# A change to a kernel

A Trainium2 kernel in raw Bass. Each change is traced through the code before it is run; then its result is given, and at the end why.

## The inputs

The reference program's inputs, by name, type and shape:

~~~text
x: float32 [32, 256, 2048]
ctx_4096: float32 [32, 256, 2048]
mask_Bx1x4096_ff1: float32 [32, 1, 2048]
L0_xattn_W_in: float32 [768, 256]
L0_xattn_b_in: float32 [768]
L0_xattn_W_out: float32 [256, 256]
L0_xattn_b_out: float32 [256]
~~~

## The kernel

This version passes the check below. Lines that stand in the diff are not repeated here, as marked.

~~~python
from contextlib import ExitStack
import concourse.bass as bass
from concourse import mybir
F32 = mybir.dt.float32
F32R = mybir.dt.float32r
BF16 = mybir.dt.bfloat16
ALU = mybir.AluOpType
ACT = mybir.ActivationFunctionType
AX_X = mybir.AxisListType.X
P = 128
BATCHES, C, T = 32, 256, 2048
HEADS, DH, CHUNK = 8, 32, 64
HALVES = C // P
ROWS = P // DH
BLOCK = 512
BLOCKS = T // BLOCK
TPB = BLOCK // P
UNIT = 256
# ... lines 19 to 27 stand in the diff
BIG = 2.0 ** 80
def attention_kernel(nc, x, ctx_in, mask, w_in_t, b_in, w_out_t, b_out, out):
    stack = ExitStack()
    with stack:
        def sb(name, shape, dt):
            return stack.enter_context(nc.sbuf_tensor(name, shape, dt))
        def banks(name, n):
            return stack.enter_context(nc.psum_tensor(name, [P, n, 512], F32))
        def sem(name):
            return stack.enter_context(nc.semaphore(name))
        ctx_raw = sb("ctx_raw", [P, BLOCKS, HALVES, BLOCK], F32)
        x_raw = sb("x_raw", [P, 2, HALVES, BLOCK], F32)
        mask_all = sb("mask_all", [P, BLOCKS, BLOCK], F32)
        y = sb("y", [P, HALVES, BLOCKS, BLOCK], F32)
        z = sb("z", [P, 2, HALVES, BLOCK], F32)
        w_hi = sb("w_hi", [P, HALVES, 3 * C], F32R)
        w_lo = sb("w_lo", [P, HALVES, 3 * C], F32R)
        wo_hi = sb("wo_hi", [P, HALVES, C], F32R)
        wo_lo = sb("wo_lo", [P, HALVES, C], F32R)
        b_cols = sb("b_cols", [P, 6], F32)
# ... lines 48 to 71 stand in the diff
        mean_var = sb("mean_var", [P, HALVES, 2], F32)
        var_eps = sb("var_eps", [P, HALVES], F32)
        rstd = sb("rstd", [P, HALVES], F32)
        shift = sb("shift", [P, HALVES], F32)
        w_raw = y[:, 0, :, :].rearrange("p a b -> p (a b)")[:, 0:HALVES * 3 * C].rearrange(
# ... lines 77 to 97 stand in the diff
        q_proj = sem("q_proj")
        k_proj = sem("k_proj")
        v_proj = sem("v_proj")
        out_proj = sem("out_proj")
        q_f_done = sem("q_f_done")
        k_f_done = sem("k_f_done")
        v_done = [sem("v_done0"), sem("v_done1")]
# ... lines 105 to 118 stand in the diff
        added = sem("added")
        stats_done = sem("stats_done")
        mean_done = sem("mean_done")
        rstd_done = sem("rstd_done")
        shift_done = sem("shift_done")
        z_done = sem("z_done")
        block = stack.enter_context(nc.Block())
        def count(B, per, n):
            return B * per + n
        def there(B, n, per):
            return not isinstance(B, int) or 0 <= per * B + n < per * BATCHES
        def unit_there(B, u):
            return there(B, u, UNITS)
        def block_there(B, n):
            return there(B, n, BLOCKS)
        def batch_there(B, n=0):
            return there(B, n, 1)
        def wait(eng, semaphore, value):
            if not (isinstance(value, int) and value <= 0):
                eng.wait_ge(semaphore, value)
        def stays(B):
            return isinstance(B, int) and B == BATCHES
        def normalised(B, j, f):
            return y[:, f, j, :] if stays(B) else z[:, j % 2, f, :]
        def batches(eng, steps):
            steps(-1)
# ... lines 145 to 151 stand in the diff
            steps(BATCHES)
        @block.sync
        def _(sp):
            sp.dma_start(w_raw, w_in_t.rearrange("(h p) n -> p h n", p=P)).then_inc(w_loaded, 16)
# ... lines 156 to 163 stand in the diff
                wait(sp, ctx_lo_done, count(B, 2 * BLOCKS, 2 * (j + 1)))
                sp.dma_start(ctx_raw[:, j, :, :],
                             ctx_in[bass.ds(B + 1, 1), :, j * BLOCK:(j + 1) * BLOCK].rearrange(
                                 "b (f p) t -> p (b f) t", p=P)).then_inc(ctx_loaded[j], 16)
            def load_mask(B, j, ahead):
                if not batch_there(B, ahead):
                    return
                wait(sp, y_done, count(B, 2 * BLOCKS, 2 * (j + 1) + 2 * BLOCKS * (ahead - 1)))
                sp.dma_start(mask_all[:, j, :],
                             mask[bass.ds(B + ahead, 1), :, j * BLOCK:(j + 1) * BLOCK].rearrange(
                                 "b a t -> (b a) t").broadcast_to([P, BLOCK])).then_inc(mask_loaded[j], 16)
            def load_x(B, j):
                if not block_there(B, j):
                    return
                wait(sp, added, count(B, 2 * BLOCKS, 2 * (j - 1)))
                sp.dma_start(x_raw[:, j % 2, :, :],
                             x[bass.ds(B, 1), :, j * BLOCK:(j + 1) * BLOCK].rearrange(
                                 "b (f p) t -> p (b f) t", p=P)).then_inc(x_loaded[j % 2], 16)
            def store(B, j, f):
                if not batch_there(B, -1):
                    return
                sp.wait_ge(z_done, count(B, 2 * BLOCKS, 2 * j + f + 1 - 2 * BLOCKS))
                sp.dma_start(out[bass.ds(B - 1, 1), f * P:(f + 1) * P, j * BLOCK:(j + 1) * BLOCK].rearrange(
                    "b p t -> (b p) t"), normalised(B, j, f)).then_inc(out_stored[j % 2][f], 16)
            def steps(B):
                load_ctx(B, 0)
                load_ctx(B, 1)
                load_mask(B, 2, 0)
                load_x(B, 0)
                load_ctx(B, 2)
                load_mask(B, 3, 0)
                load_x(B, 1)
                for f in range(HALVES):
                    store(B, 0, f)
                load_ctx(B, 3)
                load_x(B, 2)
                load_mask(B, 0, 1)
                for j in (1, 2):
                    for f in range(HALVES):
                        store(B, j, f)
                load_x(B, 3)
                load_mask(B, 1, 1)
                for f in range(HALVES):
                    store(B, 3, f)
            batches(sp, steps)
            for j in range(2):
                for f in range(HALVES):
# ... lines 211 to 224 stand in the diff
                    last = pe.matmul(o_bank[:, 1, f:f + 1], wo_raw[:, h, f * P:(f + 1) * P],
                                     b_cols[:, 4 + h:5 + h], start=(h == 0), stop=(h == 1))
            last.then_inc(pe_const, 1)
            def project_qk(B, n, f, proj, col):
                terms = [(w_hi, ctx_hi), (w_lo, ctx_hi), (w_hi, ctx_lo)]
                for a, (w, c) in enumerate(terms):
                    for h in range(HALVES):
                        last = pe.matmul(proj_bank[:, f, :], w[:, h, col + f * P:col + (f + 1) * P],
                                         c[:, n % 2, h, :], start=(a == 0 and h == 0), stop=(a == 2 and h == 1))
                last.then_inc(proj, 1)
            def project_q(B, n, f):
                if not block_there(B, n):
                    return
                if f == 0:
                    pe.wait_ge(ctx_hi_done, count(B, 2 * BLOCKS, 2 * (n + 1)))
                    pe.wait_ge(ctx_lo_done, count(B, 2 * BLOCKS, 2 * (n + 1)))
                if not isinstance(B, int) or BLOCKS * B + n >= 3:
                    pe.wait_ge(y_done, count(B, 2 * BLOCKS, 2 * (n - 3) + f + 1))
                elif BLOCKS * B + n >= 1:
                    pe.wait_ge(v_done[f], count(B, BLOCKS, n))
                project_qk(B, n, f, q_proj, 0)
            def project_k(B, n, f):
                if not block_there(B, n):
                    return
                pe.wait_ge(q_f_done, count(B, 2 * BLOCKS, 2 * n + f + 1))
                project_qk(B, n, f, k_proj, C)
            def project_v(B, n, f):
                if not block_there(B, n):
                    return
                pe.wait_ge(k_f_done, count(B, 2 * BLOCKS, 2 * n + f + 1))
                for t in range(2):
                    terms = [(ctx_hi, w_hi), (ctx_hi, w_lo), (ctx_lo, w_hi)]
                    for a, (c, w) in enumerate(terms):
                        for h in range(HALVES):
                            tok = (2 * f + t) * P
                            last = pe.matmul(proj_bank[:, f, t * C:(t + 1) * C], c[:, n % 2, h, tok:tok + P],
                                             w[:, h, 2 * C:3 * C], start=(a == 0 and h == 0),
                                             stop=(a == 2 and h == 1))
                last.then_inc(v_proj, 1)
            def project_out(B, m, f):
                if not block_there(B, m):
                    return
                if f == 0:
                    pe.wait_ge(o_lo_done, count(B, UNITS, UPB * (m + 1)))
                if block_there(B, m + 2):
                    pe.wait_ge(v_done[f], count(B, BLOCKS, m + 3))
                else:
                    pe.wait_ge(y_done, count(B, 2 * BLOCKS, 2 * (m - 1) + f + 1))
                terms = [(wo_hi, o_hi), (wo_lo, o_hi), (wo_hi, o_lo)]
                for a, (w, o) in enumerate(terms):
                    for h in range(HALVES):
# ... lines 276 to 306 stand in the diff
                if h == 0:
# ... lines 308 to 314 stand in the diff
                        "p (c k) -> p c k", k=CHUNK).unsqueeze(2)
                    pe.matmul(row_bank[half, r // 2, :], ones_row[r * DH:r * DH + 1, :],
                              masked.broadcast_to([1, CPU, HALVES, CHUNK]), start=True, stop=False,
                              skip_group_check=True)
                for c in range(CPU):
                    tokens = slice(h * UNIT + c * CHUNK, h * UNIT + (c + 1) * CHUNK)
                    for f in range(HALVES):
                        at = (c * HALVES + f) * CHUNK
                        for r in range(ROWS):
                            head = slice(r * DH, (r + 1) * DH)
                            half = slice((r % 2) * CHUNK, (r % 2 + 1) * CHUNK)
                            last = pe.matmul(row_bank[half, r // 2, at:at + CHUNK], q_f[head, j % 2, f, tokens],
# ... lines 327 to 390 stand in the diff
                if part == 0:
                    act.wait_ge(ctx_loaded[n % BLOCKS], count(B, 16, 16 * (n // BLOCKS + 1)))
                    wait(act, v_proj, count(B, 2 * BLOCKS, 2 * (n - 1)))
# ... lines 394 to 432 stand in the diff
                if not block_there(B, n):
                    return
                act.wait_ge(k_proj, count(B, 2 * BLOCKS, 2 * n + f + 1))
                act.activation(k_f[:, n % 2, f, :], proj_bank[:, f, :], ACT.Identity,
                               bias=b_cols[:, 2 + f:3 + f]).then_inc(k_f_done, 1)
            def values(B, n):
                if not block_there(B, n):
                    return
# ... lines 441 to 450 stand in the diff
                if not batch_there(B, -1):
                    return
                if j == 0 and f == 0:
                    act.wait_ge(rstd_done, B)
                    act.wait_ge(shift_done, count(B, 2, 0))
                if not stays(B):
                    wait(act, out_stored[j % 2][f], count(B, 32, 16 * (j // 2) - 32))
                act.activation(normalised(B, j, f), y[:, f, j, :], ACT.Identity, bias=shift[:, f:f + 1],
                               scale=rstd[:, f:f + 1]).then_inc(z_done, 1)
            def steps(B):
# ... lines 461 to 483 stand in the diff
        def _(pool):
            pool.memset(ident[:, :], 0.0).then_inc(pool_const, 1)
            pool.wait_ge(pool_const, 1)
            pool.affine_select(out=ident[:, :], in_=ident[:, :], compare_op=ALU.not_equal, fill=1.0, base=0,
# ... lines 488 to 505 stand in the diff
                pool.wait_ge(ctx_hi_done, count(B, 2 * BLOCKS, 2 * n + part + 1))
                tokens = slice(part * UNIT, (part + 1) * UNIT)
                pool.tensor_tensor(ctx_lo[:, n % 2, :, tokens], ctx_raw[:, n % BLOCKS, :, tokens],
                                   ctx_hi[:, n % 2, :, tokens].bitcast(F32), ALU.subtract).then_inc(ctx_lo_done, 1)
            def add_residual(B, m, f):
                if not block_there(B, m):
                    return
                pool.wait_ge(y_done, count(B, 2 * BLOCKS, 2 * m + f + 1))
                if f == 0:
                    pool.wait_ge(x_loaded[m % 2], count(B, 16 * BLOCKS // 2, 16 * (m // 2 + 1)))
                part = y[:, f, m % BLOCKS, :]
                pool.tensor_tensor(part, part, x_raw[:, m % 2, f, :], ALU.add).then_inc(added, 1)
            def reciprocal_std(B):
                if not batch_there(B, -1):
                    return
                pool.wait_ge(mean_done, count(B, 2, 0))
                pool.tensor_tensor(rstd[:, :], var_eps[:, :], minus_half[:, :], ALU.pow).then_inc(rstd_done, 1)
            def steps(B):
                for u in range(UNITS):
                    j, h = u // UPB, u % UPB
                    if u == 3:
                        reciprocal_std(B)
# ... lines 528 to 564 stand in the diff
                dve.wait_ge(mask_loaded[n % BLOCKS], count(B, 16, 16 * (n // BLOCKS + 1)))
# ... lines 566 to 600 stand in the diff
                    return
# ... lines 602 to 611 stand in the diff
                    return
                dve.wait_ge(out_proj, count(B, 2 * BLOCKS, 2 * m + f + 1))
                if f == 0:
                    dve.wait_ge(mask_loaded[m % BLOCKS], count(B, 16, 16 * (m // BLOCKS + 1)))
                wait(dve, z_done, count(B, 2 * BLOCKS, 2 * (m + 1 - BLOCKS) - 1 + f))
                dve.scalar_tensor_tensor(out=y[:, f, m % BLOCKS, :], in0=proj_bank[:, f, :],
                                         scalar=b_final[:, f:f + 1], in1=mask_all[:, m % BLOCKS, :],
                                         op0=ALU.add, op1=ALU.mult).then_inc(y_done, 1)
            def statistics(B, m):
                if not block_there(B, m):
                    return
                for f in range(HALVES):
                    dve.wait_ge(added, count(B, 2 * BLOCKS, 2 * m + f + 1))
                    dve.bn_stats(stats[:, f, m % BLOCKS, :], y[:, f, m % BLOCKS, :]).then_inc(stats_done, 1)
            def mean_and_variance(B):
                if not batch_there(B, -1):
                    return
                dve.wait_ge(stats_done, count(B, 2 * BLOCKS, 0))
                dve.tensor_copy(var_eps[:, :], stats[:, :, 0, 1])
                for f in range(HALVES):
                    last = dve.bn_aggr(mean_var[:, f, :], stats[:, f, :, :].rearrange("p j s -> p (j s)"))
                last.then_inc(mean_done, 1)
                dve.wait_ge(mean_done, count(B, 2, -1))
                dve.tensor_scalar(var_eps[:, :], mean_var[:, :, 1], EPS, None, ALU.add).then_inc(mean_done, 1)
            def mean_shift(B):
                if not batch_there(B, -1):
                    return
                dve.wait_ge(rstd_done, B)
                dve.tensor_tensor(shift[:, :], mean_var[:, :, 0], rstd[:, :], ALU.mult).then_inc(shift_done, 1)
                dve.wait_ge(shift_done, count(B, 2, -1))
                dve.tensor_scalar(shift[:, :], shift[:, :], -1.0, None, ALU.mult).then_inc(shift_done, 1)
# ... lines 643 to 650 stand in the diff
                        masked_keys(B, j + 1)
                        statistics(B, j - 2)
# ... lines 653 to 663 stand in the diff
    import concourse.bacc as bacc
    from concourse.bass_utils import run_bass_kernel_spmd
    arrays = {
        "x": np.ascontiguousarray(x),
        "ctx": np.ascontiguousarray(ctx_4096),
        "mask": np.ascontiguousarray(mask_Bx1x4096_ff1),
        "w_in_t": np.ascontiguousarray(np.asarray(L0_xattn_W_in).T),
        "b_in": np.ascontiguousarray(np.asarray(L0_xattn_b_in).reshape(-1, P).T),
        "w_out_t": np.ascontiguousarray(np.asarray(L0_xattn_W_out).T),
        "b_out": np.ascontiguousarray(np.asarray(L0_xattn_b_out).reshape(-1, P).T),
    }
    nc = bacc.Bacc("TRN2", target_bir_lowering=False, num_devices=1)
    args = [nc.dram_tensor(name, a.shape, mybir.dt.from_np(a.dtype), kind="ExternalInput").ap()
            for name, a in arrays.items()]
    out = nc.dram_tensor("out", (BATCHES, C, T), F32, kind="ExternalOutput").ap()
    attention_kernel(nc, *args, out)
    return run_bass_kernel_spmd(nc, [arrays], core_ids=[0]).results[0]["out"]
~~~

## The check

Each version is built for the chip and then run in the instruction-level simulator with its race detector on. The run must end, and the outputs must be finite and agree with the reference within bounds. A version can fail by a data race, a semaphore race, a deadlock, NaN or inf, wrong values, a read of memory that it has not written, or a refusal by the build. The simulator fills memory that was never written with NaN and refuses most reads of bytes that still belong to an earlier tile.

## Change 1, to the kernel above

~~~diff
--- before.py
+++ after.py
@@ -19,9 +19,7 @@
 UPB = BLOCK // UNIT
 UNITS = T // UNIT
 CPU = UNIT // CHUNK
-CHUNKS = T // CHUNK
-GROUPS = BATCHES * CHUNKS // P
-VCOLS = DH + 1
+CPB = BLOCK // CHUNK
 SLOTS = CPU * HALVES
 EPS = 1e-5
 SCALE = DH ** -0.5
@@ -48,24 +46,19 @@
         bo_cols = sb("bo_cols", [P, HALVES], F32)
         b_final = sb("b_final", [P, HALVES], F32)
         ident = sb("ident", [P, P], F32)
-        query_diag = sb("query_diag", [P, CHUNK], F32)
-        minus_same_half = sb("minus_same_half", [P, P], F32R)
         ones_row = sb("ones_row", [P, CHUNK], BF16)
-        neg_cols = sb("neg_cols", [P, BATCHES * CHUNKS], F32)
         minus_half = sb("minus_half", [P, HALVES], F32)
-        minus_f = sb("minus_f", [P, P], F32)
         ctx_hi = sb("ctx_hi", [P, 2, HALVES, BLOCK], F32R)
         ctx_lo = sb("ctx_lo", [P, 2, HALVES, BLOCK], F32R)
         q_f = sb("q_f", [P, 2, HALVES, BLOCK], F32)
         k_f = sb("k_f", [P, 2, HALVES, BLOCK], F32)
-        v_f = sb("v_f", [P, 2, UPB, CPU, ROWS, VCOLS], F32)
+        v_f = sb("v_f", [P, 2, CPB, P], F32)
         neg_rows = sb("neg_rows", [P, 2, BLOCK], BF16)
-        key_bias = sb("key_bias", [P, CHUNKS], F32)
-        row_max = sb("row_max", [P, 2, 2 * SLOTS], F32)
-        max_diag = sb("max_diag", [P, 2, 2, SLOTS, CHUNK], F32R)
-        prob = sb("prob", [P, 2, CPU, ROWS, CHUNK], F32)
-        recip = sb("recip", [P, 2, SLOTS], F32)
-        o_norm = sb("o_norm", [P, 2, C], F32)
+        row_max = sb("row_max", [P, 2 * SLOTS], F32)
+        prob = sb("prob", [P, 2, 2, SLOTS, CHUNK], F32)
+        sums = sb("sums", [P, 2 * SLOTS], F32)
+        recip = sb("recip", [P, 2, 2 * SLOTS], F32)
+        prob_t = sb("prob_t", [P, 2, 2, CPU, 2, CHUNK], F32)
         o_hi = sb("o_hi", [P, 2, HALVES, BLOCK], F32R)
         o_lo = sb("o_lo", [P, 2, HALVES, BLOCK], F32R)
         stats = sb("stats", [P, HALVES, BLOCKS, 6], F32)
@@ -77,21 +70,17 @@
             "p (h n) -> p h n", h=HALVES)
         wo_raw = y[:, 0, :, :].rearrange("p a b -> p (a b)")[:, HALVES * 3 * C:HALVES * 4 * C].rearrange(
             "p (h n) -> p h n", h=HALVES)
-        mask_groups = y[:, 1, 0, :].rearrange("p (a k) -> p a k", k=CHUNK)
-        mask_twice = y[:, 1, 1, :].rearrange("p (b k) -> p b k", k=CHUNK)
         proj_bank = banks("proj_bank", 2)
         row_bank = banks("row_bank", 2)
-        col_bank = banks("col_bank", 2)
+        turn_bank = banks("turn_bank", 2)
         o_bank = banks("o_bank", 2)
         w_loaded = sem("w_loaded")
-        groups_loaded = sem("groups_loaded")
         ctx_loaded = [sem(f"ctx_loaded{j}") for j in range(BLOCKS)]
         mask_loaded = [sem(f"mask_loaded{j}") for j in range(BLOCKS)]
         x_loaded = [sem(f"x_loaded{j}") for j in range(2)]
         out_stored = [[sem(f"out_stored{j}{f}") for f in range(HALVES)] for j in range(2)]
         pool_const = sem("pool_const")
         dve_const = sem("dve_const")
-        act_const = sem("act_const")
         pe_const = sem("pe_const")
         ctx_hi_done = sem("ctx_hi_done")
         ctx_lo_done = sem("ctx_lo_done")
@@ -105,14 +94,14 @@
         neg_done = sem("neg_done")
         rows_done = sem("rows_done")
         max_done = sem("max_done")
-        diag_done = sem("diag_done")
-        cols_done = sem("cols_done")
-        key_bias_done = sem("key_bias_done")
+        less_done = sem("less_done")
         exp_done = sem("exp_done")
-        pv_done = sem("pv_done")
+        sums_done = sem("sums_done")
         recip_done = sem("recip_done")
         norm_done = sem("norm_done")
         turned = sem("turned")
+        prob_t_done = sem("prob_t_done")
+        pv_done = sem("pv_done")
         o_hi_done = sem("o_hi_done")
         o_lo_done = sem("o_lo_done")
         y_done = sem("y_done")
@@ -145,7 +134,7 @@
             steps(0)
             steps(1)
             steps(2)
-            with eng.Fori(3, BATCHES - 4, 4) as B:
+            with nc.Fori(3, BATCHES - 4, 4, engines=[eng.engine], hint_back_edge=True) as B:
                 for ahead in range(4):
                     steps(B + ahead)
             steps(BATCHES - 1)
@@ -156,8 +145,6 @@
             sp.dma_start(wo_raw, w_out_t.rearrange("(h p) n -> p h n", p=P)).then_inc(w_loaded, 16)
             sp.dma_start(b_cols[:, :], b_in).then_inc(w_loaded, 16)
             sp.dma_start(bo_cols[:, :], b_out).then_inc(w_loaded, 16)
-            sp.dma_start(mask_groups, mask.rearrange("b a (c k) -> (b a c) k", k=CHUNK)
-                         .rearrange("(g p) k -> p g k", p=P)).then_inc(groups_loaded, 16)
             def load_ctx(B, j):
                 if not batch_there(B, 1):
                     return
@@ -211,14 +198,6 @@
                     sp.wait_ge(out_stored[j][f], 16 * BATCHES * BLOCKS // 2)
         @block.tensor
         def _(pe):
-            for a in range(GROUPS):
-                pe.wait_ge(dve_const, 2 + a)
-                if a >= 1:
-                    pe.wait_ge(act_const, a)
-                if a == 0:
-                    pe.wait_ge(pool_const, 2)
-                pe.transpose(o_bank[:, 0, 0:P], mask_twice[:, (a % 4) * 2:(a % 4) * 2 + 2, :],
-                             ident[:, :]).then_inc(pe_const, 1)
             pe.wait_ge(w_loaded, 64)
             for f in range(HALVES):
                 for h in range(HALVES):
@@ -276,31 +255,7 @@
                         last = pe.matmul(proj_bank[:, f, :], w[:, h, f * P:(f + 1) * P], o[:, m % 2, h, :],
                                          start=(a == 0 and h == 0), stop=(a == 2 and h == 1))
                 last.then_inc(out_proj, 1)
-            def scores_by_column(B, u):
-                if not unit_there(B, u):
-                    return
-                j, h = u // UPB, u % UPB
-                wait(pe, exp_done, count(B, UNITS, u))
-                for c in range(CPU):
-                    tokens = slice(h * UNIT + c * CHUNK, h * UNIT + (c + 1) * CHUNK)
-                    for f in range(HALVES):
-                        at = (c * HALVES + f) * CHUNK
-                        for r in range(ROWS):
-                            head = slice(r * DH, (r + 1) * DH)
-                            half = slice((r % 2) * CHUNK, (r % 2 + 1) * CHUNK)
-                            pe.matmul(col_bank[half, r // 2, at:at + CHUNK], k_f[head, j % 2, f, tokens],
-                                      q_f[head, j % 2, f, tokens], start=(c == 0 and f == 0), stop=False,
-                                      skip_group_check=True)
-            def subtract_max(B, u):
-                if not unit_there(B, u):
-                    return
-                pe.wait_ge(diag_done, count(B, UNITS, u + 1))
-                for b in range(2):
-                    last = pe.matmul(col_bank[:, b, :], minus_same_half[:, :],
-                                     max_diag[:, u % 2, b, :, :].rearrange("p a q -> p (a q)"),
-                                     start=False, stop=True, skip_group_check=True)
-                last.then_inc(cols_done, 1)
-            def scores_by_row(B, u):
+            def scores(B, u):
                 if not unit_there(B, u):
                     return
                 j, h = u // UPB, u % UPB
@@ -308,7 +263,7 @@
                     pe.wait_ge(neg_done, count(B, BLOCKS, j + 1))
                     pe.wait_ge(q_f_done, count(B, 2 * BLOCKS, 2 * (j + 1)))
                     pe.wait_ge(k_f_done, count(B, 2 * BLOCKS, 2 * (j + 1)))
-                wait(pe, max_done, count(B, UNITS, u))
+                wait(pe, less_done, count(B, UNITS, u))
                 for r in range(ROWS):
                     half = slice((r % 2) * CHUNK, (r % 2 + 1) * CHUNK)
                     masked = neg_rows[r * DH:r * DH + 1, j % 2, h * UNIT:(h + 1) * UNIT].rearrange(
@@ -327,64 +282,55 @@
                                              k_f[head, j % 2, f, tokens], start=False,
                                              stop=(c == CPU - 1 and f == 1), skip_group_check=True)
                 last.then_inc(rows_done, 1)
+            def turn(B, u):
+                if not unit_there(B, u):
+                    return
+                wait(pe, prob_t_done, count(B, UNITS, u))
+                pe.wait_ge(norm_done, count(B, UNITS, u + 1))
+                for b in range(2):
+                    for c in range(CPU):
+                        last = pe.transpose(turn_bank[:, b, c * P:(c + 1) * P],
+                                            prob[:, u % 2, b, c * HALVES:(c + 1) * HALVES, :].rearrange(
+                                                "p f k -> p (f k)"), ident[:, :])
+                last.then_inc(turned, 1)
             def probs_times_v(B, u):
                 if not unit_there(B, u):
                     return
                 j, h = u // UPB, u % UPB
-                pe.wait_ge(exp_done, count(B, UNITS, u + 1))
                 pe.wait_ge(v_done[h], count(B, BLOCKS, j + 1))
-                wait(pe, o_lo_done, count(B, UNITS, u))
-                pe.matmul(o_bank[0:CHUNK, 1, 0:1], prob[0:DH, u % 2, 0, 0, :], v_f[0:DH, j % 2, h, 0, 0, 0:1],
-                          start=True, stop=True, skip_group_check=True)
-                for t in range(2):
-                    for a in range(ROWS):
-                        for i in range(2):
-                            keys = slice(i * CHUNK, (i + 1) * CHUNK)
-                            for c in range(2):
-                                at = (t * ROWS + a) * VCOLS
-                                last = pe.matmul(o_bank[c * CHUNK:(c + 1) * CHUNK, i, at:at + VCOLS],
-                                                 prob[keys, u % 2, 2 * t + c, 2 * (a % 2) + a // 2, :],
-                                                 v_f[keys, j % 2, h, 2 * t + c, a, :],
-                                                 start=(t == 0 and a == 0), stop=(t == 1 and a == ROWS - 1),
-                                                 skip_group_check=True)
+                wait(pe, o_lo_done, count(B, UNITS, u - 1))
+                pe.wait_ge(prob_t_done, count(B, UNITS, u + 1))
+                for c in range(CPU):
+                    tokens = slice(h * UNIT + c * CHUNK, h * UNIT + (c + 1) * CHUNK)
+                    for r in range(ROWS):
+                        for f in range(HALVES):
+                            head = slice(r * DH, (r + 1) * DH)
+                            keys = slice(f * CHUNK, (f + 1) * CHUNK)
+                            last = pe.matmul(o_bank[head, f, tokens], v_f[keys, j % 2, h * CPU + c, head],
+                                             prob_t[keys, u % 2, r // 2, c, r % 2, :], start=True, stop=True,
+                                             skip_group_check=True)
                 last.then_inc(pv_done, 1)
-            def turn(B, u):
-                if not unit_there(B, u):
-                    return
-                pe.wait_ge(norm_done, count(B, UNITS, u + 1))
-                for t in range(2):
-                    for f in range(HALVES):
-                        at = (f * 2 + t) * P
-                        last = pe.transpose(o_bank[:, 0, at:at + P], o_norm[:, t, f * P:(f + 1) * P], ident[:, :])
-                last.then_inc(turned, 1)
-            pe.wait_ge(dve_const, GROUPS + 5)
-            pe.wait_ge(act_const, GROUPS)
-            pe.wait_ge(pool_const, 5)
+            pe.wait_ge(dve_const, 5)
+            pe.wait_ge(pool_const, 4)
             def steps(B):
                 for u in range(UNITS):
                     j, h = u // UPB, u % UPB
-                    scores_by_column(B, u)
-                    scores_by_row(B, u + 1)
-                    subtract_max(B, u)
-                    for f in range(HALVES):
-                        if h == 0:
-                            project_q(B, j + 1, f)
-                        else:
-                            project_v(B, j + 1, f)
-                    probs_times_v(B, u)
+                    scores(B, u + 1)
                     for f in range(HALVES):
                         if h == 0:
                             project_k(B, j + 1, f)
                         else:
                             project_out(B, j - 1, f)
                     turn(B, u)
+                    for f in range(HALVES):
+                        if h == 0:
+                            project_v(B, j + 1, f)
+                        else:
+                            project_q(B, j + 2, f)
+                    probs_times_v(B, u)
             batches(pe, steps)
         @block.scalar
         def _(act):
-            for a in range(GROUPS):
-                act.wait_ge(pe_const, a + 1)
-                act.activation(neg_cols[:, a * P:(a + 1) * P], o_bank[:, 0, 0:P], ACT.Copy,
-                               scale=SCALE).then_inc(act_const, 1)
             def split_ctx(B, n, part):
                 if not block_there(B, n):
                     return
@@ -394,39 +340,34 @@
                 tokens = slice(part * UNIT, (part + 1) * UNIT)
                 act.activation(ctx_hi[:, n % 2, :, tokens], ctx_raw[:, n % BLOCKS, :, tokens],
                                ACT.Copy).then_inc(ctx_hi_done, 1)
-            def biases(B):
-                if not batch_there(B):
-                    return
-                wait(act, exp_done, count(B, UNITS, 0))
-                act.activation(key_bias[:, :], neg_cols[:, bass.ds(B * CHUNKS, CHUNKS)],
-                               ACT.Copy).then_inc(key_bias_done, 1)
-                act.wait_ge(key_bias_done, count(B, 1, 1))
             def exponentials(B, u):
                 if not unit_there(B, u):
                     return
-                act.wait_ge(cols_done, count(B, UNITS, u + 1))
+                act.wait_ge(less_done, count(B, UNITS, u + 1))
+                part = prob[:, u % 2, :, :, :].rearrange("p b a k -> p (b a k)")
+                act.activation(part, part, ACT.Exp, scale=SCALE).then_inc(exp_done, 1)
+            def turned_probs(B, u):
+                if not unit_there(B, u):
+                    return
+                act.wait_ge(turned, count(B, UNITS, u + 1))
                 wait(act, pv_done, count(B, UNITS, u - 1))
-                for c in range(CPU):
-                    cols = slice(c * HALVES * CHUNK, (c + 1) * HALVES * CHUNK)
-                    last = act.activation(prob[:, u % 2, c, :, :].rearrange("p a q -> p (a q)").rearrange(
-                        "p (b n) -> p b n", b=2), col_bank[:, :, cols], ACT.Exp,
-                        bias=key_bias[:, CPU * u + c:CPU * u + c + 1], scale=SCALE)
-                last.then_inc(exp_done, 1)
+                act.activation(prob_t[:, u % 2, :, :, :, :].rearrange("p b c i q -> p (b c i q)"),
+                               turn_bank[:, :, :].rearrange("p b n -> p (b n)"),
+                               ACT.Copy).then_inc(prob_t_done, 1)
             def high_attention(B, u):
                 if not unit_there(B, u):
                     return
                 m, h = u // UPB, u % UPB
-                act.wait_ge(turned, count(B, UNITS, u + 1))
+                act.wait_ge(pv_done, count(B, UNITS, u + 1))
                 if h == 0:
                     wait(act, out_proj, count(B, 2 * BLOCKS, 2 * (m - 1)))
-                act.activation(o_hi[:, m % 2, :, h * UNIT:(h + 1) * UNIT],
-                               o_bank[:, 0, :].rearrange("p (f q) -> p f q", f=HALVES),
-                               ACT.Copy).then_inc(o_hi_done, 1)
+                tokens = slice(h * UNIT, (h + 1) * UNIT)
+                act.activation(o_hi[:, m % 2, :, tokens], o_bank[:, :, tokens], ACT.Copy).then_inc(o_hi_done, 1)
             def queries(B, n, f):
                 if not block_there(B, n):
                     return
                 act.wait_ge(q_proj, count(B, 2 * BLOCKS, 2 * n + f + 1))
-                wait(act, cols_done, count(B, UNITS, UPB * (n - 1)))
+                wait(act, rows_done, count(B, UNITS, UPB * (n - 1)))
                 act.activation(q_f[:, n % 2, f, :], proj_bank[:, f, :], ACT.Identity,
                                bias=b_cols[:, f:f + 1]).then_inc(q_f_done, 1)
             def keys(B, n, f):
@@ -441,10 +382,10 @@
                 act.wait_ge(v_proj, count(B, 2 * BLOCKS, 2 * n + 2))
                 wait(act, pv_done, count(B, UNITS, UPB * (n - 1)))
                 for c in range(2):
-                    for i in range(2):
+                    for f in range(HALVES):
                         src = proj_bank[c * CHUNK:(c + 1) * CHUNK, 1, :].rearrange(
-                            "p (t a i d) -> p t a i d", t=2, a=ROWS, i=2)[:, :, :, i, :]
-                        last = act.activation(v_f[i * CHUNK:(i + 1) * CHUNK, n % 2, 1, c:CPU:2, :, 0:DH], src,
+                            "p (t f d) -> p t f d", t=2, f=HALVES)[:, :, f, :]
+                        last = act.activation(v_f[f * CHUNK:(f + 1) * CHUNK, n % 2, CPU + c:CPB:2, :], src,
                                               ACT.Copy)
                 last.then_inc(v_done[1], 1)
             def normalise(B, j, f):
@@ -461,23 +402,25 @@
                 for u in range(UNITS):
                     j, h = u // UPB, u % UPB
                     high_attention(B, u - 1)
-                    if u == 0:
-                        biases(B)
-                    exponentials(B, u)
-                    split_ctx(B, j + 2, h)
                     if 3 <= u < 3 + BLOCKS:
                         normalise(B, u - 3, 0)
                     if h == 0:
-                        queries(B, j + 1, 0)
-                        queries(B, j + 1, 1)
+                        keys(B, j + 1, 0)
+                    exponentials(B, u + 1)
+                    if h == 0:
+                        keys(B, j + 1, 1)
+                    turned_probs(B, u)
+                    if h == 0:
+                        split_ctx(B, j + 2, 1)
                     else:
-                        values(B, j + 1)
+                        split_ctx(B, j + 3, 0)
                     if 3 <= u < 3 + BLOCKS:
                         normalise(B, u - 3, 1)
                     if h == 0:
-                        keys(B, j + 1, 0)
-                        keys(B, j + 1, 1)
-            act.wait_ge(act_const, GROUPS)
+                        values(B, j + 1)
+                    else:
+                        queries(B, j + 2, 0)
+                        queries(B, j + 2, 1)
             act.wait_ge(w_loaded, 64)
             batches(act, steps)
         @block.gpsimd
@@ -488,18 +431,15 @@
                                pattern=[[-1, P]], channel_multiplier=1).then_inc(pool_const, 1)
             pool.memset(minus_half[:, :], -0.5).then_inc(pool_const, 1)
             pool.memset(ones_row[:, :], 1.0).then_inc(pool_const, 1)
-            pool.memset(v_f[:, :, :, :, :, :], 1.0).then_inc(pool_const, 1)
-            pool.wait_ge(pool_const, 5)
-            pool.wait_ge(dve_const, GROUPS + 5)
-            def diagonal(B, u):
-                if not unit_there(B, u):
-                    return
-                pool.wait_ge(max_done, count(B, UNITS, u + 1))
-                wait(pool, cols_done, count(B, UNITS, u - 1))
-                pool.tensor_tensor(max_diag[:, u % 2, :, :, :].rearrange("p b a q -> p (b a) q"),
-                                   query_diag[:, :].unsqueeze(1).broadcast_to([P, 2 * SLOTS, CHUNK]),
-                                   row_max[:, u % 2, :].unsqueeze(2).broadcast_to([P, 2 * SLOTS, CHUNK]),
-                                   ALU.mult).then_inc(diag_done, 1)
+            pool.wait_ge(pool_const, 4)
+            def divide(B, u):
+                if not unit_there(B, u):
+                    return
+                pool.wait_ge(recip_done, count(B, UNITS, u + 1))
+                part = prob[:, u % 2, :, :, :].rearrange("p b a k -> p (b a) k")
+                pool.tensor_tensor(part, part,
+                                   recip[:, u % 2, :].unsqueeze(2).broadcast_to([P, 2 * SLOTS, CHUNK]),
+                                   ALU.mult).then_inc(norm_done, 1)
             def low_ctx(B, n, part):
                 if not block_there(B, n):
                     return
@@ -528,37 +468,22 @@
                     if h == 0:
                         add_residual(B, j - 2, 0)
                         add_residual(B, j - 2, 1)
-                    diagonal(B, u + 1)
-                    low_ctx(B, j + 2, h)
+                        low_ctx(B, j + 2, 1)
+                    else:
+                        low_ctx(B, j + 3, 0)
+                    divide(B, u + 1)
             batches(pool, steps)
         @block.vector
         def _(dve):
-            dve.memset(minus_f[:, :], 0.0).then_inc(dve_const, 1)
-            dve.wait_ge(groups_loaded, 16)
-            for a in range(GROUPS):
-                if a >= 4:
-                    dve.wait_ge(pe_const, a - 3)
-                dve.tensor_scalar(mask_twice[:, (a % 4) * 2:(a % 4) * 2 + 2, :],
-                                  mask_groups[:, a, :].unsqueeze(1).broadcast_to([P, 2, CHUNK]),
-                                  0.0, -BIG, ALU.is_le, ALU.mult).then_inc(dve_const, 1)
-            dve.wait_ge(dve_const, GROUPS + 1)
-            for r in range(2):
-                rows = slice(r * CHUNK, (r + 1) * CHUNK)
-                last = dve.memset(minus_f[rows, rows], -1.0)
-            last.then_inc(dve_const, 1)
-            dve.wait_ge(dve_const, GROUPS + 2)
-            dve.tensor_copy(minus_same_half[:, :], minus_f[:, :])
-            dve.wait_ge(pool_const, 2)
-            dve.tensor_tensor(query_diag[:, :], ident[:, 0:CHUNK], ident[:, CHUNK:P], ALU.add)
             dve.wait_ge(w_loaded, 64)
-            dve.tensor_copy(w_hi[:, :, :], w_raw)
+            dve.tensor_copy(w_hi[:, :, :], w_raw).then_inc(dve_const, 1)
             dve.tensor_copy(wo_hi[:, :, :], wo_raw).then_inc(dve_const, 1)
-            dve.wait_ge(dve_const, GROUPS + 3)
-            dve.tensor_tensor(w_lo[:, :, :], w_raw, w_hi[:, :, :].bitcast(F32), ALU.subtract)
+            dve.wait_ge(dve_const, 2)
+            dve.tensor_tensor(w_lo[:, :, :], w_raw, w_hi[:, :, :].bitcast(F32), ALU.subtract).then_inc(dve_const, 1)
             dve.tensor_tensor(wo_lo[:, :, :], wo_raw, wo_hi[:, :, :].bitcast(F32), ALU.subtract).then_inc(dve_const, 1)
-            dve.wait_ge(pe_const, GROUPS + 1)
+            dve.wait_ge(pe_const, 1)
             dve.tensor_tensor(b_final[:, :], o_bank[:, 1, 0:HALVES], bo_cols[:, :], ALU.add).then_inc(dve_const, 1)
-            dve.wait_ge(dve_const, GROUPS + 5)
+            dve.wait_ge(dve_const, 5)
             def masked_keys(B, n):
                 if not block_there(B, n):
                     return
@@ -566,35 +491,33 @@
                 wait(dve, rows_done, count(B, UNITS, UPB * (n - 1)))
                 dve.tensor_scalar(neg_rows[:, n % 2, :], mask_all[:, n % BLOCKS, :], 0.0, -BIG, ALU.is_le,
                                   ALU.mult).then_inc(neg_done, 1)
-            def row_maxima(B, u):
+            def less_maximum(B, u):
                 if not unit_there(B, u):
                     return
                 dve.wait_ge(rows_done, count(B, UNITS, u + 1))
-                wait(dve, diag_done, count(B, UNITS, u - 1))
-                dve.tensor_reduce(row_max[:, u % 2, :],
-                                  row_bank[:, :, :].rearrange("p b (a k) -> p (b a) k", k=CHUNK),
-                                  AX_X, ALU.max).then_inc(max_done, 1)
-            def divide(B, u):
-                if not unit_there(B, u):
-                    return
-                dve.wait_ge(pv_done, count(B, UNITS, u + 1))
-                heads = o_bank[:, :, 0:SLOTS * VCOLS].rearrange("p i (a v) -> p i a v", v=VCOLS)
-                dve.reciprocal(recip[:, :, :].unsqueeze(3), heads[:, :, :, DH:VCOLS]).then_inc(recip_done, 1)
-                dve.wait_ge(recip_done, count(B, UNITS, u + 1))
-                wait(dve, turned, count(B, UNITS, u))
-                dve.tensor_tensor(
-                    o_norm[:, :, :].rearrange("p t c -> p (t c)").rearrange("p (s i d) -> p i s d", i=2, d=DH),
-                    heads[:, :, :, 0:DH],
-                    recip[:, :, :].unsqueeze(3).broadcast_to([P, 2, SLOTS, DH]),
-                    ALU.mult).then_inc(norm_done, 1)
+                banks = row_bank[:, :, :].rearrange("p b (a k) -> p (b a) k", k=CHUNK)
+                dve.tensor_reduce(row_max[:, :], banks, AX_X, ALU.max).then_inc(max_done, 1)
+                wait(dve, turned, count(B, UNITS, u - 1))
+                dve.wait_ge(max_done, count(B, UNITS, u + 1))
+                dve.tensor_tensor(prob[:, u % 2, :, :, :].rearrange("p b a k -> p (b a) k"), banks,
+                                  row_max[:, :].unsqueeze(2).broadcast_to([P, 2 * SLOTS, CHUNK]),
+                                  ALU.subtract).then_inc(less_done, 1)
+            def reciprocal_sums(B, u):
+                if not unit_there(B, u):
+                    return
+                dve.wait_ge(exp_done, count(B, UNITS, u + 1))
+                dve.tensor_reduce(sums[:, :], prob[:, u % 2, :, :, :].rearrange("p b a k -> p (b a) k"),
+                                  AX_X, ALU.add).then_inc(sums_done, 1)
+                wait(dve, norm_done, count(B, UNITS, u - 1))
+                dve.wait_ge(sums_done, count(B, UNITS, u + 1))
+                dve.reciprocal(recip[:, u % 2, :], sums[:, :]).then_inc(recip_done, 1)
             def low_attention(B, u):
                 if not unit_there(B, u):
                     return
                 m, h = u // UPB, u % UPB
                 dve.wait_ge(o_hi_done, count(B, UNITS, u + 1))
                 tokens = slice(h * UNIT, (h + 1) * UNIT)
-                dve.tensor_tensor(o_lo[:, m % 2, :, tokens],
-                                  o_bank[:, 0, :].rearrange("p (f q) -> p f q", f=HALVES),
+                dve.tensor_tensor(o_lo[:, m % 2, :, tokens], o_bank[:, :, tokens],
                                   o_hi[:, m % 2, :, tokens].bitcast(F32), ALU.subtract).then_inc(o_lo_done, 1)
             def values(B, n):
                 if not block_there(B, n):
@@ -602,10 +525,10 @@
                 dve.wait_ge(v_proj, count(B, 2 * BLOCKS, 2 * n + 1))
                 wait(dve, pv_done, count(B, UNITS, UPB * (n - 1) - 1))
                 for c in range(2):
-                    for i in range(2):
+                    for f in range(HALVES):
                         src = proj_bank[c * CHUNK:(c + 1) * CHUNK, 0, :].rearrange(
-                            "p (t a i d) -> p t a i d", t=2, a=ROWS, i=2)[:, :, :, i, :]
-                        last = dve.tensor_copy(v_f[i * CHUNK:(i + 1) * CHUNK, n % 2, 0, c:CPU:2, :, 0:DH], src)
+                            "p (t f d) -> p t f d", t=2, f=HALVES)[:, :, f, :]
+                        last = dve.tensor_copy(v_f[f * CHUNK:(f + 1) * CHUNK, n % 2, c:CPU:2, :], src)
                 last.then_inc(v_done[0], 1)
             def output(B, m, f):
                 if not block_there(B, m):
@@ -643,8 +566,8 @@
             def steps(B):
                 for u in range(UNITS):
                     j, h = u // UPB, u % UPB
+                    less_maximum(B, u + 1)
                     low_attention(B, u - 1)
-                    row_maxima(B, u + 1)
                     if u == 3:
                         mean_shift(B)
                     if h == 0:
@@ -653,11 +576,11 @@
                         if u == 2:
                             mean_and_variance(B)
                     else:
-                        values(B, j + 1)
-                    divide(B, u)
-                    if h == 1:
                         output(B, j - 1, 0)
                         output(B, j - 1, 1)
+                    reciprocal_sums(B, u + 1)
+                    if h == 0:
+                        values(B, j + 1)
             batches(dve, steps)
 def kernel(x, ctx_4096, mask_Bx1x4096_ff1, L0_xattn_W_in, L0_xattn_b_in, L0_xattn_W_out, L0_xattn_b_out):
     import numpy as np
~~~

### Trace

1. Hunks in order.
- Constants: `CHUNKS`, `GROUPS`, `VCOLS` go; `CPB` = 8 comes.
- SBUF: `v_f` [P,2,8,128], `row_max` and `sums` [P,16], `prob` [P,2,2,8,64], `recip` [P,2,16], new `prob_t`; the column-path buffers go.
- `col_bank` becomes `turn_bank`; still 8 banks.
- Semaphores: `less_done`, `sums_done`, `prob_t_done` come; five go.
- The loop becomes `nc.Fori(..., engines=[eng.engine], hint_back_edge=True)`.
- SP: mask-group load removed.
- PE: mask transposes removed, with the wait `pool_const, 2`; `scores` waits on `less_done`; new `turn` and `probs_times_v`; new step order.
- ACT: in-place exp, `turned_probs`, `high_attention` reads both `o_bank` banks; new order.
- POOL: `divide`; its wait on `dve_const` goes.
- DVE: new constants, `less_maximum`, `reciprocal_sums`; new order.

2. Constants. `pool_const` gets 4 increments; PE waits for 4 before any `turn`, which covers `ident`. `dve_const` gets 2+2+1 = 5; `pe_const` gets 1. `w_raw` lives in `y`, first overwritten by `output` after `dve.wait_ge(dve_const, 5)`. POOL touches `y` only after `y_done`. The counts agree.

3. Deadlock in `steps(-1)`? Only blocks and units with global index ≥ 0 exist. At u=4 ACT runs `split_ctx(4,1)`?: j=2, h=0 gives `split_ctx(B, j+2, 1)` = block 4, part 1, global block 0. Part 0 of block 4 comes from `split_ctx(B, j+3, 0)` at u=3. Order is part 0, then 1, so counts 1, 2 match `low_ctx`. PE: `project_q(4)` at u=5, `project_k(4)` and `project_v(4)` at u=6, `scores(8)` at u=7. ACT: `queries(4)` u=5, `keys(4)` and `values(4)` u=6. At u=5 `split_ctx(5,0)` waits `v_proj` at count −8+8 = 0, skipped. At u=7 `split_ctx(6,0)` waits `v_proj` ≥ 2, met at u=6. At u=7 `project_q(5)` takes the branch `v_done[f]` ≥ count(−1,4,5) = 1, met by `values(4)` on both engines at u=6. DVE `masked_keys(4)` runs at u=6. The prologue ends.

4. Steady state, block j, h=0 (u=2j). PE: `scores(u+1)`, k(j+1), `turn(u)`, v(j+1), pv(u). ACT: `high_attention(u-1)`, keys f0, exp(u+1), keys f1, `turned_probs(u)`, split, values(j+1). `turn(u)` needs `norm_done` u+1, from POOL `divide(u)` in the step before, preceded by `low_ctx(j+2,0)`, whose `split_ctx` waits `v_proj` of block j, done earlier. `project_v(j+1,f)` needs keys f; keys f1 stands after exp(u+1), which needs DVE `less_maximum(u+1)`, first in its step. No cycle.

h=1: PE `project_out(j-1,f)` waits `v_done[f]` ≥ m+3 = j+2, that is values(j+1), run at the end of the h=0 step. `project_q(j+2,f)` waits `y_done` ≥ 2(j−1)+f+1, from `output(j-1,f)`, issued by DVE in this step after `less_maximum(u+1)` and `low_attention(u-1)`. `turn(u)` needs `divide(u)` of the earlier step. `o_lo_done` ≥ 2j for `project_out(j-1)` comes from `low_attention(2j-1)` at u=2j. All move.

Last trips: in B=31, `project_out(2)` has no block 4 and waits `y_done` of block 1; `steps(32)` at u=0 evacuates unit −1 and at u=1 projects block −1 after `y_done` of block −2. The chain on `proj_bank` out → q → k → v → out holds.

5. `prob` slot u%2. DVE writes it after `rows_done` u+1 and `turned` ≥ u−1, so `turn(u-2)` has completed; that turn followed divide, recip, sum and exp of u−2. Exp waits `less_done`; the sum waits `exp_done`; `divide` waits `recip_done`, which follows `sums_done`. `row_bank` is rewritten after `less_done` ≥ u. Closed.

6. `row_max` is now single. The reduce of unit u writes it after `rows_done` ≥ u+1; `scores(u)` waited `less_done` ≥ u, so the subtract of u−1 that read it is complete. Ordered through PE.

7. `sums` is single. Can the reduce of unit u overwrite it while `reciprocal(u-1)` reads? The reduce waits only `exp_done` ≥ u+1. Chain back: exp(u) ← `less_done` u+1 ← subtract(u), a DVE instruction issued after `reciprocal(u-1)`, with its own waits `turned` ≥ u−1 and `max_done`. `turn(u-2)` covers only `recip_done` of u−2. `scores(u)` is issued in PE step u−1 ahead of `turn(u-1)`. For odd u, the preceding PE work is pv(u−2): only recip u−2. DVE waits before the reduce include, for odd u (step h=0), `max_done`, `o_hi_done` of u−2, `added`; `o_hi_done` does not reach recip u−1. The chain back from `exp_done` holds no wait on `recip_done` u. What links them is a later DVE instruction's completion increment. The Trainium skill, page "PSUM — Partial Sum Buffer", states that the VectorE queue is strict FIFO, and "VectorE: DVE Perf Modes" states that one intervening DVE op removes the measured same-engine read-after-write; for write-after-read it does not say. Here several ops intervene and subtract(u) has completed by semaphore before the write. The kernel guards comparable same-engine reuse explicitly elsewhere, so the pair stays open as possible.

8. `recip` slot: rewritten after `norm_done` ≥ u−1, the `divide(u-2)` that read it. Closed.

9. `turn_bank` and `prob_t`. `turn(u)` waits `prob_t_done` ≥ u; ACT reads after `turned` u+1. `prob_t` slot is rewritten after `pv_done` ≥ u−1. Sound.

10. `o_bank`. Unit u writes `o_bank[head, f, tokens]`, columns 0..255 for h=0 and 256..511 for h=1, in both banks, all 128 partitions. The wait changed to `wait(pe, o_lo_done, count(B, UNITS, u - 1))`: evacuation of unit u−2, the same columns. Unit u−1 is read by ACT `high_attention(u-1)` and DVE `low_attention(u-1)` from the same two banks. Is pv(u) ordered after them? ACT: pv(u) waits `prob_t_done` ≥ u+1; `turned_probs(u)` is issued after `high_attention(u-1)`, with ACT ops between. DVE `low_attention(u-1)` sits in step u. For h=1, `project_q(j+2)` precedes pv(u) and waits `y_done` from `output(j-1)`, issued after `low_attention(u-1)`. For h=0, u=2j: PE waits before pv(u) are `less_done` ≥ u+1 (step u−1), `norm_done` u+1 (recip(u), step u−1), `k_f_done` from keys f1 after exp(u+1), which needs `less_maximum(u+1)`; that is issued before `low_attention(u-1)`. `v_done[0]` ≥ j+1 is values(j), two steps old. Nothing orders pv(2j) after `low_attention(2j-1)`. Example B=0, u=2: PE writes columns 0..255 while DVE may read 256..511 of the same bank and quadrants. The Trainium skill, page "PSUM — Partial Sum Buffer", states that two engines on one bank × quadrant collide even at disjoint columns. This is a bank conflict in every block.

11. Layout. The transpose input is [query halves, (f k)], output [(f k), (i q)]; `prob_t[keys, …, r//2, c, r%2, :]` matches. `v_f[keys f, chunk, head]` holds channels f·128.., chunk 2t+c and 4+2t+c. Output [32, 64] at partition 32r gives channel f·128+32r. `start=True` overwrites only its columns. Values agree. Row tiles f=0, 1 write different banks, both in pv and r pairs in `scores`: unchanged there.

12. Build. How `nc.Fori` treats `engines` and `hint_back_edge` is not printed; the Trainium skill does not say. Two-bank PSUM reads on ACT and DVE take one PSUM input each; POOL operands are SBUF.

13. Weighing. No deadlock or wrong layout appears. The fault that follows from printed lines is the unordered PE write against the DVE read in `o_bank` on even units; `sums` is a weaker second. Forecast: a data race on `o_bank`.

Verdict before the run: it fails with a data race (chance of passing: 42 in 100).

### Result

The version failed with a data race.

~~~text
PsumBankConflict: PSUM bank conflict (core 0): PE WRITE(o_bank) and the earlier DVE READ(o_bank) both use PSUM bank 6, partitions 0-31, and nothing orders them: the earlier instruction is DVE instruction #26 and engine PE is only synchronized with DVE instructions through #25.
Prior Instruction I-10591 : DVE TensorTensor wait:S[o_hi_done]>=1 out=[dt.float32r@o_lo_set:[[2048, 128], [512, 2], [1, 256]]] in=[dt.float32@o_bank_set:[[1024, 128], [512, 2], [1, 256]], dt.float32@o_hi_set:[[2048, 128], [512, 2], [1, 256]]] op=AluOpType.subtract  update:S[o_lo_done]++1
Current Instruction I-1016 :  PE Matmult wait:S[prob_t_done]>=2 out=[dt.float32@o_bank_set+256:[[1024, 32], [1, 64]]] in=[dt.float32@prob_t_set+1024:[[2048, 64], [1, 64]], dt.float32@v_f_set+512:[[2048, 64], [1, 32]]] start_tensor_calc=True stop_tensor_calc=True tile_size=(64, 32) tile_position=(0, 0) 
~~~

## Trying a fix

Step 10 found it. DVE #26, `o_hi_done`>=1, is `low_attention(0)`; the PE write, `prob_t_done`>=2 at +256, is `probs_times_v` of unit 1, bank 6. Odd units race too while `project_q` still takes its `v_done` branch. The `u - 1` wait must become `u`.

~~~diff
--- before.py
+++ after.py
@@ -299,5 +299,5 @@
                 j, h = u // UPB, u % UPB
                 pe.wait_ge(v_done[h], count(B, BLOCKS, j + 1))
-                wait(pe, o_lo_done, count(B, UNITS, u - 1))
+                wait(pe, o_lo_done, count(B, UNITS, u))
                 pe.wait_ge(prob_t_done, count(B, UNITS, u + 1))
                 for c in range(CPU):
~~~

`o_lo_done` >= u follows both readers of unit u-1, since `low_attention` itself waits for `o_hi_done`. The new risk is a cycle: `low_attention(u-1)` stands behind `less_maximum(u+1)`, but that needs only `scores(u+1)` and `turn(u-1)`, both issued before `probs_times_v(u)`. The single `sums` looks ordered through the completed subtract, `less_done` and `exp_done`. A hidden fault in values or in left-out lines remains possible, but passing is likelier. Chance of passing: 86 in 100.

The patched version passed the check.

The run confirms that the one-line wait clears the reported conflict and exposes no second fault; the patched version was not run on a chip. It cures the fault and gives up overlapping `probs_times_v(u)` with the evacuation of unit u−1. The `v_done[f]` branch that the try names stands before only one odd unit that exists, u=1 of B=0.

## Why change 1 failed

The deciding rule comes from the Trainium skill, "PSUM — Partial Sum Buffer": two engines must not use one bank × quadrant at once, even at disjoint columns. On a chip an overlap raises `PSUM_COLLISION` and the reader can get wrong data. Before the change, `probs_times_v` waited for `o_lo_done` at `count(B, UNITS, u)`, so every read of the previous unit had completed before PE wrote either bank.

The trace in hindsight. Step 10 decided it: right wait, banks and rule. Its cover for odd units, "For h=1, `project_q(j+2)` precedes pv(u) and waits `y_done`", fails at B=0, j=0, where n=2 < 3 selects `v_done[f]` ≥ 2, met before `low_attention(0)`. It also fails in B=31 at u=5 and u=7, where `project_q(j+2)` does not exist. Step 13's "on even units" therefore omits u=1, the first conflict, and those two units of B=31. The u=2 example follows from the code but was not reported.

Step 7's `sums` reuse stands unchanged in the patched version, so the checker accepts it; that settles nothing about the chip. Step 12's doubt on `nc.Fori` is settled: the build accepted it. Step 11 is wrong that the row tiles in `scores` write different banks: r=0 and r=1 share bank 0 of `row_bank`, and r=2 and r=3 share bank 1, on separate partition halves; those lines are unchanged and were not reported.

To carry over. When a change relaxes the wait before a PSUM write, check the write by bank × quadrant against every access of another engine that may still be running. Disjoint columns, as with the column halves here, do not separate the two. Where an indirect wait is claimed as cover, evaluate its branch on the first and last trips too.
